# Relational graph network layers with windowed one-hot edge sums and attention

A Trainium2 kernel in raw Bass, and a series of changes to it. Each change is traced through the code, then its result is given.

The kernel sums messages over 212500 edges into 12500 nodes, five times, with dense work between the sums. Edges are taken in `NG` = 208 groups of 1024, as `STEPS` = 52 steps of `SLOTS` = 4 buffers. Pool gathers source rows into `gbuf`, the vector engine (DVE) compares destinations with a 128-node window to make `onehot`, and the tensor engine (PE) multiplies rows by `onehot` into `ps_agg`. In sum 3 the scalar engine (ACT), PE and DVE also compute a `Tanh` attention weight per edge and window. Engines are ordered only by semaphores, several of which get an opening increment so that the first trip passes, and the DVE's own dependences by `dve.drain()` or a semaphore.

## The inputs

The reference program's inputs, by name, type and shape:

~~~text
x: float32 [12500, 32]
src: int32 [212500]
dst: int32 [212500]
edge_type_16: int32 [212500]
edge_type_86: int32 [212500]
edge_weight: float32 [212500]
edge_weight1: float32 [212500, 1]
L0_gnn_weight: float32 [8, 32, 32]
L0_gnn_w_comp: float32 [16, 8]
L1_gnn_W: float32 [3, 32, 32]
L1_gnn_b: float32 [32]
L2_gnn_weight: float32 [16, 32, 32]
L2_gnn_w_comp: float32 [86, 16]
L2_gnn_self_loop_weight: float32 [32, 32]
L2_gnn_A1_w: float32 [32, 32]
L2_gnn_A1_b: float32 [32]
L2_gnn_A2_w: float32 [32, 32]
L2_gnn_A2_b: float32 [32]
L2_gnn_rel_emb: float32 [86, 32]
~~~

## The kernel

This version passes the check below. Parts that the changes do not touch are left out, as marked.

~~~python
from contextlib import ExitStack
import numpy as np
import concourse.bass as bass
from concourse import mybir
from concourse.alu_op_type import AluOpType as ALU
F32 = mybir.dt.float32
I32 = mybir.dt.int32
ACT = mybir.ActivationFunctionType
X_AXIS = mybir.AxisListType.X
P = 128
N = 12500
E = 212500
D = 32
R0, B0 = 16, 8
R2, B2 = 86, 16
NT = (N + P - 1) // P
NPAD = NT * P
TAIL = N - (NT - 1) * P
CH = 8
GROUP = CH * P
NG = (E + GROUP - 1) // GROUP
SLOTS = 4
STEPS = NG // SLOTS
LAST = E - (NG - 1) * GROUP
LP, LC = LAST // CH, LAST % CH
IC = (NG + SLOTS) * CH
WIN = 128
SW = NPAD + WIN
HG = NG // 2
BT = 14
NB = NT // BT
FT = 2 * STEPS
RP = R2 // 2
PAIR = 2 * (D + 1)
ROW2 = PAIR + D
HALF = [(0, 21), (21, 22)]
WB_DMAS = 12
BUILD = [(0, 0, 7), (0, 7, 7), (0, 14, 7), (1, 21, 7), (1, 28, 7), (1, 35, 7), (1, 42, 1)]
NBUILD = len(BUILD)
HALF_DONE = [3, 7]
EPS = 1e-5
FAR = -1.0e6
def gnn_kernel(nc, x, src, dst, et16, et86, ew, ew1, w0, comp0, w1, b1, w2, comp2, selfw,
               a1w, a1b, a2w, a2b, rel, out):
    def scratch(name, shape, dt=F32):
        return nc.dram_tensor(name, shape, dt, kind="Internal").ap()
    table0 = scratch("table0", (NPAD * R0, D))
    table2 = scratch("table2", (NPAD * RP, ROW2))
    nodes = [scratch(f"nodes{i}", (NPAD, D)) for i in range(4)]
    meta_d = scratch("meta_d", (NG, 2), I32)
    ctx = ExitStack()
    with ctx:
        def sb(name, shape, dt=F32):
            return ctx.enter_context(nc.sbuf_tensor(name, shape, dt))
        def sem(name):
            return ctx.enter_context(nc.semaphore(name))
# ... lines 57 to 66 left out
        X = sb("X", [P, NT * D])
        H = sb("H", [P, FT * D])
        O = sb("O", [P, FT * D])
# ... lines 70 to 148 left out
        ps_wide = ctx.enter_context(nc.psum_tensor("ps_wide", [P, 4, 512], F32))
        ps_agg = ctx.enter_context(nc.psum_tensor("ps_agg", [P, 512], F32))
        ps_t = ctx.enter_context(nc.psum_tensor("ps_t", [P, 512], F32))
        ps_z = ctx.enter_context(nc.psum_tensor("ps_z", [P, 512], F32))
        ps_h = ctx.enter_context(nc.psum_tensor("ps_h", [P, 512], F32))
# ... lines 154 to 184 left out
        s_last = sem("last_rows_known")
        s_curr = sem("last_sources_rows_gathered")
        s_w2p = sem("w2_product")
        s_w2c = sem("w2_copied")
        s_ypad = sem("yhat_padding_set")
        s_out = sem("output_written")
        s_carry = sem("waits_carried")
        tile = [{n: sem(f"tile{f}_{n}") for n in ("h_ready", "h_staged", "h_turned", "ht_ready", "made", "copied")}
                for f in range(3)]
        s_t0 = [sem("table0_stored_0"), sem("table0_stored_1")]
        s_t2 = [sem("table2_stored_0"), sem("table2_stored_1")]
        s_round = sem("table2_round_made")
        s_rcopy = sem("table2_round_copied")
        blk = [{n: sem(f"block{e}_{n}") for n in ("staged", "turned", "read", "u_ready", "u_stored")}
               for e in range(5)]
        s_var = [sem(f"variance_ready_{n}") for n in range(4)]
        s_std = [sem(f"deviation_ready_{n}") for n in range(4)]
        s_cst = sem("last_rows_staged")
        s_ct = sem("last_rows_turned")
# ... lines 204 to 210 left out
        s_xt = sem("xhat_turned")
        s_xtc = sem("xhat_turned_copied")
        s_zd = sem("yhat_window_ready")
        s_pp = [sem("products_ready_0"), sem("products_ready_1")]
        s_sc = sem("scores_ready")
        s_att = sem("attention_ready")
        s_msg = sem("messages_ready")
        WIDTH = [D, D, D, ROW2, D]
        CHN = [D + 3, D, D, D, D]
        IDX = [idx_a, idx_h, idx_h, idx_a, idx_h]
        TABLE = [table0, nodes[0], nodes[1], table2, nodes[3]]
        X3 = X[:, :].rearrange("p (t c) -> p t c", c=D)
        def cols(t, i, w):
            return t[:, bass.ds(i * (BT * w), BT * w)]
        def by_tile(a, c=D):
            return a.rearrange("p (t c) -> p t c", c=c)
        def over(a, n):
            return a.unsqueeze(2).to_broadcast([P, a.shape[1], n])
        def carry_wait(eng):
            eng.sem_inc(s_carry, 1)
        def first_then_loop(eng, n):
            yield 0
            with eng.Fori(1, n) as i:
                yield i
        block = ctx.enter_context(nc.Block())
        @block.sync
        def _(sp):
            def edge_array(to, a, done, n=E):
                c0 = (NG - 1) * CH
                sp.dma_start(to[:, 0:c0].rearrange("p (g c) -> p g c", c=CH),
                             a[0:(NG - 1) * GROUP].rearrange("(g p c) -> p g c", p=P, c=CH)).then_inc(done, 16)
                at = (NG - 1) * GROUP
                full, rest = (n - at) // CH, (n - at) % CH
                sp.dma_start(to[0:full, c0:c0 + CH],
                             a[at:at + full * CH].rearrange("(p c) -> p c", c=CH)).then_inc(done, 16)
                sp.dma_start(to[full:full + 1, c0:c0 + rest],
                             a[at + full * CH:n].rearrange("(o c) -> o c", o=1)).then_inc(done, 16)
# ... lines 248 to 257 left out
            for h in range(2):
                rows = HG - h
                sp.dma_start(drow_i[0:rows, h, :],
                             dst[h * HG * GROUP:(h * HG + rows) * GROUP].rearrange("(p n) -> p n", n=GROUP)).then_inc(s_rows, 16)
            sp.dma_start(drow_i[HG - 1:HG, 1, :], dst[E - GROUP:E].rearrange("(p n) -> p n", p=1)).then_inc(s_rows, 16)
            edge_array(dst_i, dst, s_dst)
# ... lines 264 to 282 left out
            with sp.Fori(0, NT // 2) as i:
                for j in range(2):
                    sp.wait_ge(tile[0]["copied"], 2 * i + j + 1)
                    sp.dma_start(table0[bass.ds(i * (2 * P * R0) + j * P * R0, P * R0), :].rearrange("(p r) c -> p (r c)", p=P),
                                 t0buf[:, j, :]).then_inc(s_t0[j], 16)
            sp.wait_ge(s_flag, 1)
            unsorted = sp.value_load(flag_i[0:1, 0:1], min_val=0, max_val=1)
            with sp.If(unsorted > 0):
# ... lines 291 to 294 left out
                sp.dma_start(trow, dst[E - GROUP:E].partition_broadcast(P)).then_inc(s_lrow, 16)
            def store_nodes(e, to, of):
                view = nodes[to].rearrange("(p t) c -> p (t c)", p=P)
                with sp.Fori(0, NB) as i:
                    sp.wait_ge(blk[e]["u_ready"], i + 1)
                    sp.dma_start(view[:, bass.ds(i * (BT * D), BT * D)], of(i)).then_inc(blk[e]["u_stored"], 16)
            store_nodes(0, 0, lambda i: ubuf[:, :])
            sp.wait_ge(sums[0]["all_added"], 1)
            edge_array(idx_a, et86, s_et86)
            store_nodes(1, 1, lambda i: ubuf[:, :])
            store_nodes(2, 2, lambda i: cols(H, i, D))
            with sp.Fori(0, NT) as t:
                for h in range(2):
                    sp.wait_ge(s_rcopy, NBUILD * t + HALF_DONE[h])
                    r0, n = HALF[h]
                    view = table2[bass.ds(t * (P * RP), P * RP), :].rearrange("(p r) c -> p (r c)", p=P)
                    sp.dma_start(view[:, r0 * ROW2:(r0 + n) * ROW2], tbuf[:, h, 0:n * ROW2]).then_inc(s_t2[h], 16)
            store_nodes(3, 3, lambda i: cols(H, i, D))
            sp.wait_ge(blk[4]["u_ready"], NB)
            sp.dma_start(out[0:(NT - 1) * P, :].rearrange("(t p) c -> p t c", p=P), X3[:, 0:NT - 1, :]).then_inc(s_out, 16)
# ... lines 315 to 317 left out
        def _(pool):
            nc.gpsimd.iota(iota_i[:, :], [[1, WIN]], base=0, channel_multiplier=0)
            nc.gpsimd.iota(pcol_i[:, :], [[1, 1]], base=0, channel_multiplier=1).then_inc(s_iota, 1)
            def gather_rows(s):
                q = sums[s]
                with pool.Fori(0, STEPS) as i:
                    for k in range(SLOTS):
                        pool.wait_ge(q["slot_free"], i * SLOTS + k + 1)
                        pool.wait_ge(q["idx_ready"], i * SLOTS + k + 1)
                        carry_wait(pool)
                        for c in range(CH):
                            nc.gpsimd.indirect_dma_start(
                                out=gbuf[:, k, c, 0:WIDTH[s]], out_offset=None, in_=TABLE[s],
                                in_offset=bass.IndirectOffsetOnAxis(ap=ibuf[:, k, c:c + 1], axis=0),
                            ).then_inc(q["gathered"][k], 16)
            for j in range(2):
                pool.wait_ge(s_t0[j], 16 * (NT // 2))
            gather_rows(0)
            pool.wait_ge(s_flag, 1)
            unsorted = pool.value_load(flag_i[0:1, 0:1], min_val=0, max_val=1)
            with pool.If(unsorted > 0):
                with pool.Fori(0, NT) as t:
                    pool.wait_ge(s_lcol, t + 1)
                    carry_wait(pool)
                    nc.gpsimd.indirect_dma_start(
                        out=lsrc_i[:, :], out_offset=None, in_=src.rearrange("(e o) -> e o", o=1),
                        in_offset=bass.IndirectOffsetOnAxis(ap=lcol[:, 0:1], axis=0)).then_inc(s_lgot, 16)
            pool.wait_ge(blk[0]["u_stored"], 16 * NB)
            gather_rows(1)
            pool.wait_ge(blk[1]["u_stored"], 16 * NB)
            gather_rows(2)
            pool.wait_ge(blk[2]["u_stored"], 16 * NB)
            pool.wait_ge(s_last, 1)
            for t in range(NT):
                nc.gpsimd.indirect_dma_start(
                    out=O[:, t * D:(t + 1) * D], out_offset=None, in_=nodes[2],
                    in_offset=bass.IndirectOffsetOnAxis(ap=last_i[:, t:t + 1], axis=0)).then_inc(s_curr, 16)
            for h in range(2):
                pool.wait_ge(s_t2[h], 16 * NT)
            gather_rows(3)
            pool.wait_ge(blk[3]["u_stored"], 16 * NB)
            gather_rows(4)
        @block.scalar
        def _(act):
            def turn_tile(f, t):
                s = tile[f]
                act.wait_ge(s["h_turned"], t + 1)
                nc.scalar.copy(hst[:, :], H[:, bass.ds(t * D, D)]).then_inc(s["h_staged"], 1)
                act.wait_ge(s["h_turned"], t + 2)
                act.wait_ge(s["made"], t + 1)
                nc.scalar.copy(ht[0:D, :], ps_h[0:D, 0:P]).then_inc(s["ht_ready"], 1)
            def roots(n, width):
                return nc.scalar.activation(stat[:, 1:1 + width, :], stat[:, 1:1 + width, :], ACT.Sqrt)
            def lay_out_rows(s, beside=None):
                q = sums[s]
                for k in range(SLOTS):
                    nc.scalar.copy(ibuf[:, k, :], IDX[s][:, k * CH:(k + 1) * CH]).then_inc(q["idx_ready"], 1)
                count = act.alloc_register(f"act_windows_{s}")
                act.reg_mov(count, 0)
                with act.Fori(0, STEPS) as i:
                    for k in range(SLOTS):
                        if s == 3:
                            attention(i, k, count)
                        act.wait_ge(q["gathered"][k], (i + 1) * (16 * CH))
                        nc.scalar.copy(ibuf[:, k, :], IDX[s][:, bass.ds(i * (SLOTS * CH) + (SLOTS + k) * CH, CH)]
                                       ).then_inc(q["idx_ready"], 1)
                    if s == 1:
                        for j in range(2):
                            turn_tile(1, 2 * i + j)
            def attention(i, k, count):
# ... lines 388 to 390 left out
                act.wait_ge(sums[3]["gathered"][k], (i + 1) * (16 * CH))
                nc.scalar.copy(xhat_e[:, :, :].rearrange("p a (b c) -> p (a b) c", c=D), gbuf[:, k, :, PAIR:ROW2]).then_inc(s_xe, 1)
                act.wait_ge(s_xt, g + 1)
                nc.scalar.copy(xhat_t[:, :, :], ps_wide[:, 2, 0:2 * P].rearrange("p (a b) -> p a b", a=2)).then_inc(s_xtc, 1)
                at = act.alloc_register(f"act_at_{k}")
                act.reg_mov(at, start)
                with act.Fori(0, windows) as w:
                    act.reg_add(count, count, 1)
                    n = act.snap(count)
                    a = act.snap(at, min_val=0, max_val=NPAD)
                    act.wait_ge(s_pp[1], n)
                    for c in range(4):
                        last = nc.scalar.copy(zdiag[D * c:D * (c + 1), c, :], big[64:64 + D, bass.ds(a, WIN)])
                    last.then_inc(s_zd, 1)
                    act.wait_ge(s_sc, n + 1)
                    nc.scalar.activation(att[:, :], score[:, :], ACT.Tanh).then_inc(s_att, 1)
                    act.reg_add(at, at, WIN)
                act.free_register(at)
            def stage_blocks(e, norm=None, width=1):
                act.wait_ge(sums[e]["all_added"], 1)
                s = blk[e]
                for i in first_then_loop(act, NB):
                    if not isinstance(i, int):
                        act.wait_ge(s["turned"], i)
                    nc.scalar.copy(stage[0:CHN[e], :], big[0:CHN[e], bass.ds(i * (BT * P), BT * P)]).then_inc(s["staged"], 1)
                    if e == 3:
                        nc.scalar.copy(cst[:, :], cols(O, i, D)).then_inc(s_cst, 1)
                        act.wait_ge(s_ct, i + 1)
                        act.wait_ge(s["turned"], i + 1)
                        nc.scalar.copy(stage[0:D, :], wide[0:D, 0:BT * P]).then_inc(s_ctc, 1)
                        act.wait_ge(s_cz, i + 1)
                    if norm is not None:
                        act.wait_ge(s_var[norm], i + 1)
                        roots(norm, width).then_inc(s_std[norm], 1)
# ... lines 425 to 440 left out
            for t in first_then_loop(act, NT):
                first = isinstance(t, int)
                turn_tile(2, t)
                act.wait_ge(tile[2]["made"], t + 2)
                nc.scalar.copy(big[64:64 + D, bass.ds(t * P, P)], ps_agg[0:D, 0:P])
                nc.scalar.copy(xh[:, :], ps_t[:, 0:D]).then_inc(tile[2]["copied"], 1)
                for r, (h, r0, n) in enumerate(BUILD):
                    half0, half_n = HALF[h]
                    rows = tbuf[:, h, 0:half_n * ROW2].rearrange("p (r c) -> p r c", c=ROW2)
                    if r0 == half0:
                        if not first:
                            act.wait_ge(s_t2[h], t * 16)
                        act.wait_ge(tile[2]["copied"], t + 1)
                        nc.scalar.copy(rows[:, :, PAIR:ROW2], xh[:, :].unsqueeze(1).to_broadcast([P, half_n, D]))
                    act.wait_ge(s_round, t * NBUILD + r + 1)
                    nc.scalar.copy(rows[:, r0 - half0:r0 - half0 + n, 0:PAIR],
                                   ps_wide[:, r % 2, 0:n * PAIR].rearrange("p (r c) -> p r c", c=PAIR)).then_inc(s_rcopy, 1)
            act.sem_inc(s_xtc, 1)
            act.wait_ge(s_idx2, 1)
            lay_out_rows(3)
            stage_blocks(3, 3)
            lay_out_rows(4)
            stage_blocks(4)
        @block.tensor
        def _(pe):
            def turn_tile(f, t):
                s = tile[f]
                pe.wait_ge(s["h_staged"], t + 1)
                nc.tensor.transpose(ps_h[0:D, 0:P], hst[:, :], ident[:, :]).then_inc(s["h_turned"], 1)
                pe.wait_ge(s["ht_ready"], t + 1)
                if f == 2:
                    carry_wait(pe)
            def windows_of_group(s, i, k, count):
                q, g = sums[s], i * SLOTS + k
                windows = pe.value_load(meta[0:1, bass.ds(g * 2 + 1, 1)], min_val=1, max_val=NT)
                if s == 3:
                    pe.wait_ge(s_xe, g + 1)
                    pe.wait_ge(s_xtc, g + 1)
                    for a in range(2):
                        last = nc.tensor.transpose(ps_wide[:, 2, a * P:(a + 1) * P],
                                                   xhat_e[:, a, :], ident[:, :])
                    last.then_inc(s_xt, 1)
                    pe.wait_ge(s_xtc, g + 2)
                    carry_wait(pe)
                with pe.Fori(0, windows) as w:
                    pe.reg_add(count, count, 1)
                    n = pe.snap(count)
                    if s == 3:
                        pe.wait_ge(s_zd, n)
                        pe.wait_ge(s_sc, n)
                        for a in range(2):
                            nc.tensor.matmul(ps_wide[:, a, :], xhat_t[:, a, :],
                                             zdiag[:, :, :].rearrange("p a b -> p (a b)"),
                                             start=True, stop=True).then_inc(s_pp[a], 1)
                        pe.wait_ge(s_msg, n)
                    pe.wait_ge(q["onehot_ready"], n)
                    pe.wait_ge(q["added"], n)
                    for c in range(CH):
                        lhs = msg[:, c, :] if s == 3 else gbuf[:, k, c, 0:CHN[s]]
                        last = nc.tensor.matmul(ps_agg[0:CHN[s], 0:WIN], lhs, onehot[:, c, :],
                                                start=(c == 0), stop=(c == CH - 1))
                    last.then_inc(q["sums_ready"], 1)
            def sum_edges(s):
                count = pe.alloc_register(f"pe_windows_{s}")
                pe.reg_mov(count, 0)
                with pe.Fori(0, STEPS) as i:
                    for k in range(SLOTS):
                        windows_of_group(s, i, k, count)
                    if s == 1:
                        for j in range(2):
                            t = 2 * i + j
                            turn_tile(1, t)
                            pe.wait_ge(tile[1]["copied"], t + 1)
                            nc.tensor.matmul(ps_z[:, 0:D], ht[0:D, :], w02[:, :], start=True, stop=False)
                            nc.tensor.matmul(ps_z[:, 0:D], ones[0:1, :], b1_s[:, :], start=False,
                                             stop=True).then_inc(tile[1]["made"], 1)
            def turn_blocks(e):
                s = blk[e]
                with pe.Fori(0, NB) as i:
                    pe.wait_ge(s["staged"], i + 1)
                    pe.wait_ge(s["read"], i + 1)
                    carry_wait(pe)
                    if e != 2:
                        for k in range(BT):
                            last = nc.tensor.transpose(turned[:, k, 0:CHN[e]], stage[0:CHN[e], k * P:(k + 1) * P],
                                                       ident[0:CHN[e], 0:CHN[e]])
                    if e in (1, 2):
                        for k in range(BT):
                            last = nc.tensor.matmul(zed[:, k, :], stage[0:D, k * P:(k + 1) * P], w1_s[:, e, :],
                                                    start=True, stop=True)
                    last.then_inc(s["turned"], 1)
                    if e == 3:
                        pe.wait_ge(s_cst, i + 1)
                        for k in range(BT):
                            last = nc.tensor.transpose(wide[0:D, k * P:(k + 1) * P], cst[:, k * D:(k + 1) * D], ident[:, :])
                        last.then_inc(s_ct, 1)
                        pe.wait_ge(s_ctc, i + 1)
                        for k in range(BT):
                            last = nc.tensor.matmul(zed[:, k, :], stage[0:D, k * P:(k + 1) * P], self_s[:, :],
                                                    start=True, stop=True)
                        last.then_inc(s_cz, 1)
            for f in range(3):
                pe.sem_inc(tile[f]["h_turned"], 1)
                pe.sem_inc(tile[f]["made"], 1)
            pe.wait_ge(s_wa, 48)
            w0v = w0_s[:, :].rearrange("b (r a o) -> b a r o", a=2, o=D)
# ... lines 547 to 552 left out
            for i in first_then_loop(pe, NT // 2):
                for j in range(2):
                    turn_tile(0, 2 * i + j)
                    if not isinstance(i, int):
                        pe.wait_ge(tile[0]["copied"], 2 * i + j - 1)
                    nc.tensor.matmul(ps_wide[:, j, :], ht[0:D, :], w0f[:, :], start=True, stop=True).then_inc(tile[0]["made"], 1)
            pe.wait_ge(s_flagp, 1)
            nc.tensor.matmul(ps_agg[0:1, 0:1], flag[:, :], ones[:, 0:1], start=True, stop=True).then_inc(s_flags, 1)
            pe.wait_ge(s_wb, 16 * WB_DMAS)
            pe.wait_ge(tile[0]["copied"], NT)
            for r, o0 in enumerate(range(0, D, 5)):
                if r >= 2:
                    pe.wait_ge(s_w2c, r - 1)
                for o in range(o0, min(o0 + 5, D)):
                    last = nc.tensor.matmul(ps_wide[0:D, r % 2, (o - o0) * R2:(o - o0 + 1) * R2], w2_s[:, :, o],
                                            comp2_s[:, :], start=True, stop=True)
                last.then_inc(s_w2p, 1)
# ... lines 570 to 576 left out
            turn_blocks(2)
            for t in first_then_loop(pe, NT):
                first = isinstance(t, int)
                turn_tile(2, t)
                if not first:
                    pe.wait_ge(tile[2]["copied"], t)
                    carry_wait(pe)
                nc.tensor.matmul(ps_agg[0:D, 0:P], a2t[:, :], ht[:, :], start=True, stop=True)
                nc.tensor.matmul(ps_t[:, 0:D], ht[:, :], a1t[:, :], start=True, stop=True).then_inc(tile[2]["made"], 1)
                for r, (h, r0, n) in enumerate(BUILD):
                    if r == 0 and not first:
                        pe.wait_ge(s_rcopy, t * NBUILD)
                    elif r == 1 and not first:
                        pe.wait_ge(s_rcopy, t * NBUILD - 1)
                    elif r >= 2:
                        pe.wait_ge(s_rcopy, t * NBUILD + r - 1)
                    nc.tensor.matmul(ps_wide[:, r % 2, 0:n * PAIR], ht[:, :],
                                     w2f[:, 2 * r0:2 * (r0 + n), :].rearrange("p r c -> p (r c)"),
                                     start=True, stop=True).then_inc(s_round, 1)
            pe.sem_inc(s_pp[1], 1)
            sum_edges(3)
            turn_blocks(3)
            sum_edges(4)
            turn_blocks(4)
        @block.vector
        def _(dve):
            V = nc.vector
            def normalise(n, i):
                xb, hb, cb = by_tile(cols(X, i, D)), by_tile(cols(H, i, D)), by_tile(cent[:, :])
                V.tensor_reduce(stat[:, 0, :], xb, X_AXIS, ALU.add)
                dve.drain()
                V.tensor_scalar(stat[:, 0, :], stat[:, 0, :], 1.0 / D, None, ALU.mult)
                dve.drain()
                V.tensor_tensor(cb, xb, over(stat[:, 0, :], D), ALU.subtract)
                dve.drain()
                V.tensor_tensor(by_tile(sq[:, :]), cb, cb, ALU.mult)
                dve.drain()
                V.tensor_reduce(stat[:, 1, :], by_tile(sq[:, :]), X_AXIS, ALU.add)
                dve.drain()
                V.tensor_scalar(stat[:, 1, :], stat[:, 1, :], 1.0 / D, EPS, ALU.mult, ALU.add).then_inc(s_var[n], 1)
                dve.wait_ge(s_std[n], i + 1)
                V.reciprocal(stat[:, 1:3, :], stat[:, 1:3, :])
                dve.drain()
                V.tensor_tensor(hb, cb, over(stat[:, 1, :], D), ALU.mult)
                dve.drain()
                V.tensor_scalar(hb, hb, 0.0, None, ALU.max)
                dve.drain()
            def sum_edges(s):
                q = sums[s]
                V.memset(big[0:64, 0:SW], 0.0)
                dve.sem_inc(q["slot_free"], SLOTS)
                dve.sem_inc(q["added"], 1)
                if s == 3:
                    dve.sem_inc(s_sc, 1)
                dve.drain()
                count = dve.alloc_register(f"dve_windows_{s}")
                dve.reg_mov(count, 0)
                at = dve.alloc_register(f"dve_at_{s}")
                with dve.Fori(0, STEPS) as i:
                    for k in range(SLOTS):
                        g = i * SLOTS + k
                        start = dve.value_load(meta[0:1, bass.ds(g * 2, 1)], min_val=0, max_val=N - 1)
                        windows = dve.value_load(meta[0:1, bass.ds(g * 2 + 1, 1)], min_val=1, max_val=NT)
                        dve.reg_mov(at, start)
                        V.tensor_copy(cur[:, :], drel[:, bass.ds(g * CH, CH)])
                        if s == 4:
                            dve.drain()
                        dve.wait_ge(q["gathered"][k], (i + 1) * (16 * CH))
                        rows = gbuf[:, k, :, 0:D]
                        if s < 3:
                            by = ew1_s if s == 0 else ew_s
                            V.tensor_tensor(rows, rows, by[:, bass.ds(g * CH, CH)].unsqueeze(2).to_broadcast([P, CH, D]), ALU.mult)
                        if s == 0:
                            V.tensor_copy(gbuf[:, k, :, D], ew_s[:, bass.ds(g * CH, CH)])
                            V.tensor_copy(gbuf[:, k, :, D + 2], lsrc[:, bass.ds(g * CH, CH)])
                        if s == 3:
                            V.tensor_copy(pick[:, :, :], par[:, :, bass.ds(g * CH, CH)].rearrange("p a c -> p c a"))
                            dve.drain()
                            V.tensor_tensor(own[:, :, :], gbuf[:, k, :, 0:PAIR].rearrange("p c (a d) -> p c a d", a=2)[:, :, :, D],
                                            pick[:, :, :], ALU.mult)
                        if s < 4:
                            dve.drain()
                        else:
                            carry_wait(dve)
                        with dve.Fori(0, windows) as w:
                            dve.reg_add(count, count, 1)
                            n = dve.snap(count)
                            a = dve.snap(at, min_val=0, max_val=NPAD)
                            V.tensor_tensor(onehot[:, :, :], iota[:, :].unsqueeze(1).to_broadcast([P, CH, WIN]),
                                            cur[:, :].unsqueeze(2).to_broadcast([P, CH, WIN]),
# ... lines 667 to 675 left out
                            dve.reg_add(at, at, WIN)
                        dve.sem_inc(q["slot_free"], 1)
                    if s == 1:
                        for j in range(2):
                            t = 2 * i + j
                            dve.wait_ge(tile[1]["made"], t + 2)
                            V.tensor_copy(O[:, bass.ds(t * D, D)], ps_z[:, 0:D]).then_inc(tile[1]["copied"], 1)
                dve.drain()
                dve.sem_inc(q["all_added"], 1)
            def attend(k, n):
                dve.drain()
                for a in range(2):
                    dve.wait_ge(s_pp[a], n + 1 if a else n)
                    h = slice(4 * a, 4 * a + 4)
                    V.tensor_tensor(prod[:, h, :], ps_wide[:, a, :].rearrange("p (a b) -> p a b", a=4), onehot[:, h, :], ALU.mult)
                    dve.drain()
                    V.tensor_reduce(raw[:, h], prod[:, h, :], X_AXIS, ALU.add)
                dve.drain()
                V.tensor_tensor(raw[:, :], raw[:, :], own[:, :, 0], ALU.add)
                dve.drain()
                V.tensor_tensor(raw[:, :], raw[:, :], own[:, :, 1], ALU.add)
                dve.drain()
                V.tensor_scalar(score[:, :], raw[:, :], float(1.0 / np.sqrt(D)), 0.0, ALU.mult, ALU.max).then_inc(s_sc, 1)
                dve.wait_ge(s_att, n)
                V.scalar_tensor_tensor(att2[:, :], att[:, :], 0.0, att[:, :], ALU.is_gt, ALU.mult)
                dve.drain()
                V.tensor_tensor(att_p[:, :, :], pick[:, :, :], att2[:, :].unsqueeze(2).to_broadcast([P, CH, 2]), ALU.mult)
                dve.drain()
                V.tensor_tensor(msg2[:, :, :, :], gbuf[:, k, :, 0:PAIR].rearrange("p c (a d) -> p c a d", a=2)[:, :, :, 0:D],
                                att_p[:, :, :].unsqueeze(3).to_broadcast([P, CH, 2, D]), ALU.mult)
                dve.drain()
                V.tensor_tensor(msg[:, :, :], msg2[:, :, 0, :], msg2[:, :, 1, :], ALU.add).then_inc(s_msg, 1)
            V.memset(X[:, (NT - 1) * D:NT * D], 0.0)
            V.memset(comp0_s[:, :, :], 0.0)
            for t in (src_i, idx_a):
                V.memset(t[:, (NG - 1) * CH:IC], 0)
            V.memset(dst_i[:, (NG - 1) * CH:NG * CH], int(FAR))
            V.memset(nxt_i[:, (NG - 1) * CH:NG * CH], int(-2 * FAR))
            for t in (ew_s, two[:, 0, :]):
# ... lines 715 to 753 left out
            dve.drain()
            dve.sem_inc(s_idx, 1)
            for i in first_then_loop(dve, NT // 2):
                for j in range(2):
                    dve.wait_ge(tile[0]["made"], 2 * i + j + 2)
                    if not isinstance(i, int):
                        dve.wait_ge(s_t0[j], i * 16)
                    V.tensor_copy(t0buf[:, j, :], ps_wide[:, j, :]).then_inc(tile[0]["copied"], 1)
            dve.wait_ge(s_dst, 48)
            dve.wait_ge(s_nxt, 48)
            V.tensor_copy(dst_f, dst_i)
            V.tensor_copy(nxt_f, nxt_i)
            dve.drain()
            V.tensor_tensor(tmp_f, dst_f, nxt_f, ALU.is_gt)
            dve.drain()
            V.tensor_reduce(flag[:, :], tmp_f, X_AXIS, ALU.add).then_inc(s_flagp, 1)
            dve.drain()
            V.tensor_tensor(tmp_f, dst_f, nxt_f, ALU.not_equal)
            dve.drain()
            V.tensor_tensor(lsrc, tmp_f, src_i[:, 0:NG * CH], ALU.mult)
            dve.wait_ge(s_meta_r, 32)
            V.tensor_tensor(drel[:, :].rearrange("p (g c) -> p g c", c=CH), dst_f.rearrange("p (g c) -> p g c", c=CH),
                            bounds_b.rearrange("p (g w) -> p g w", w=2)[:, :, 0].unsqueeze(2).to_broadcast([P, NG, CH]),
                            ALU.subtract)
            dve.wait_ge(s_flags, 1)
            V.tensor_scalar(flag_i[:, :], ps_agg[0:1, 0:1], 0.0, None, ALU.is_gt).then_inc(s_flag, 1)
            for r, o0 in enumerate(range(0, D, 5)):
                n = min(5, D - o0)
                dve.wait_ge(s_w2p, r + 1)
                V.tensor_copy(w2f[0:D, :, o0:o0 + n],
                              ps_wide[0:D, r % 2, 0:n * R2].rearrange("p (o r) -> p r o", r=R2)).then_inc(s_w2c, 1)
            dve.wait_ge(s_w2p, 8)
            V.tensor_copy(w2f[:, :, D], ps_z[0:D + 1, 0:R2])
            V.tensor_tensor(w02[:, :], w1_s[:, 0, :], w1_s[:, 2, :], ALU.subtract)
            dve.sem_inc(tile[1]["copied"], 1)
            for e in range(5):
                dve.sem_inc(blk[e]["read"], 1)
            dve.wait_ge(s_ew, 48)
            dve.wait_ge(s_ew1, 48)
# ... lines 793 to 795 left out
            with dve.If(unsorted > 0):
# ... lines 797 to 800 left out
                dve.drain()
                dve.sem_inc(s_lused, 1)
                with dve.Fori(0, NG) as g:
                    V.tensor_scalar(base[:, :], base[:, :], float(E - GROUP), None, ALU.min)
                    V.tensor_copy(node[:, :], pcol[:, :])
                    dve.drain()
                    dve.wait_ge(s_lrow, g * 16 + 16)
                    carry_wait(dve)
                    with dve.Fori(0, NT) as t:
                        V.scalar_tensor_tensor(keyed, trow, node[:, 0:1], key, ALU.is_equal, ALU.mult)
                        dve.drain()
                        V.tensor_reduce(found[:, 0:1], keyed, X_AXIS, ALU.max)
                        dve.drain()
                        V.scalar_tensor_tensor(found[:, 1:2], found[:, 0:1], 0.0, base[:, :], ALU.is_gt, ALU.mult)
# ... lines 815 to 820 left out
                    V.tensor_scalar(base[:, :], base[:, :], float(GROUP), None, ALU.add)
                    dve.drain()
                    dve.sem_inc(s_lused, 1)
                with dve.Fori(0, NT) as t:
                    V.tensor_scalar(lcol[:, :], last_e[:, bass.ds(t, 1)], -1.0, 0.0, ALU.add, ALU.max).then_inc(s_lcol, 1)
                    dve.wait_ge(s_lgot, t * 16 + 16)
                    carry_wait(dve)
                    V.tensor_copy(last_e[:, bass.ds(t, 1)], lsrc_i[:, :])
                    dve.drain()
            for i in first_then_loop(dve, NB):
                xb = by_tile(cols(X, i, D))
                dve.wait_ge(blk[0]["turned"], i + 1)
                V.tensor_tensor(xb, xb, turned[:, :, 0:D], ALU.add)
# ... lines 834 to 840 left out
                dve.drain()
                if not isinstance(i, int):
                    dve.wait_ge(blk[0]["u_stored"], i * 16)
                V.tensor_tensor(by_tile(ubuf[:, :]), by_tile(cols(H, i, D)), over(cols(dinv, i, 1), D),
                                ALU.mult).then_inc(blk[0]["u_ready"], 1)
            dve.sem_inc(tile[1]["h_ready"], 1)
            with dve.If(unsorted > 0):
                V.tensor_copy(last_f[:, :], last_e[:, :])
# ... lines 849 to 878 left out
            with dve.Fori(0, NB) as i:
# ... lines 880 to 884 left out
                dve.drain()
                V.scalar_tensor_tensor(xb, by_tile(sq[:, :]), 0.0, xb, ALU.max, ALU.add)
                dve.drain()
                normalise(2, i)
                dve.sem_inc(blk[2]["u_ready"], 1)
            dve.sem_inc(tile[2]["h_ready"], 1)
            sum_edges(3)
            V.tensor_scalar(mask[:, :], deg[:, :], 0.0, None, ALU.is_gt)
            dve.wait_ge(s_curr, 16 * NT)
            dve.drain()
            with dve.Fori(0, NB) as i:
                xb = by_tile(cols(X, i, D))
                dve.wait_ge(s_cz, i + 1)
# ... lines 898 to 905 left out
                normalise(3, i)
                dve.sem_inc(blk[3]["u_ready"], 1)
            sum_edges(4)
            V.tensor_scalar(mask[:, :], deg[:, :], 1.0, None, ALU.max)
# ... lines 910 to 919 left out
INS = ["x", "src", "dst", "edge_type_16", "edge_type_86", "edge_weight", "edge_weight1", "L0_gnn_weight",
       "L0_gnn_w_comp", "L1_gnn_W", "L1_gnn_b", "L2_gnn_weight", "L2_gnn_w_comp", "L2_gnn_self_loop_weight",
       "L2_gnn_A1_w", "L2_gnn_A1_b", "L2_gnn_A2_w", "L2_gnn_A2_b", "L2_gnn_rel_emb"]
def kernel(**inputs):
# ... lines 924 to 927 left out
    for name in INS:
        a = np.ascontiguousarray(inputs[name])
        arrays[f"in_{name}"] = a
        args.append(nc.dram_tensor(f"in_{name}", a.shape, mybir.dt.from_np(a.dtype), kind="ExternalInput").ap())
    out = nc.dram_tensor("out", (N, D), F32, kind="ExternalOutput").ap()
# ... lines 933 to 936 left out
~~~

## The check

Each version is built for the chip and then run in the instruction-level simulator with its race detector on. The run must end, and the outputs must be finite and agree with the reference within bounds. A version can fail by a data race (a PSUM bank conflict among them), a semaphore race, a deadlock, NaN or inf, wrong values, a read of memory that it has not written, or a refusal by the build. The simulator fills memory that was never written with NaN and refuses most reads of bytes that still belong to an earlier tile.

## Change 1, to the kernel above

~~~diff
--- before.py
+++ after.py
@@ -683,7 +683,6 @@
                 dve.drain()
                 dve.sem_inc(q["all_added"], 1)
             def attend(k, n):
-                dve.drain()
                 for a in range(2):
                     dve.wait_ge(s_pp[a], n + 1 if a else n)
                     h = slice(4 * a, 4 * a + 4)
~~~

The change removes the `dve.drain()` that opens `attend`, so the function begins with its wait on `s_pp[0]`. Two things are to be checked: whether the write of `onehot` just before `attend` is complete when the multiply into `prod` reads it, and whether `own` and `pick`, written before the window loop, are complete when `attend` reads them.

`V.tensor_tensor(onehot[:, :, :], ...)` and the multiply into `prod[:, h, :]` are both DVE instructions. With the drain gone, `dve.wait_ge(s_pp[a], n + 1 if a else n)` with `a` = 0 is what opens `attend`. The PE raises `s_pp[0]` with the matmul of `xhat_t` and `zdiag`, for which it waits on `s_zd` and `s_sc`; its `pe.wait_ge(q["onehot_ready"], n)` comes only afterwards. So `s_pp[0]` at `n` says nothing about `onehot` of window `n`. The Trainium skill's page "VectorE: DVE Perf Modes" states that the gap after a DVE op does not make a same-engine read after write safe, so the place in the queue gives no order either. The first multiply, `h` = 0 to 3, reads 512 of the 1024 columns just written with nothing that says they are complete.

`pick` is followed by its own drain before `own` is computed, and for `s == 3` the branch `if s < 4:` drains again before the window loop. Both are complete at every entry to `attend`. The read of `onehot` remains a data race from the first window on.

Verdict: it fails with a data race.

Result: the version failed with a data race.

~~~text
RaceCondition: Single-core race (core 0)
READ(onehot) without proper synchronization with prior op WRITE(onehot) which is DVE instruction #4090, but this READ is only synchronized with DVE instructions through #4089.
Prior Instruction I-4681 : DVE TensorTensor out=[dt.float32@onehot_set:[[1024, 128], [1, 1024]]] in=[dt.float32@iota_set:[[128, 128], [0, 8], [1, 128]], dt.float32@cur_set:[[8, 128], [1, 8], [0, 128]]] op=AluOpType.is_equal  update:S[sum3_onehot_ready]++1
Current Instruction I-4683 : DVE TensorTensor wait:S[products_ready_0]>=R[DVE_DVE_dve_windows_3_snap_4677] out=[dt.float32@prod_set:[[1024, 128], [1, 512]]] in=[dt.float32@ps_wide_set:[[2048, 128], [1, 512]], dt.float32@onehot_set:[[1024, 128], [1, 512]]] op=AluOpType.mult 
~~~

## Change 2, to the kernel above

~~~diff
--- before.py
+++ after.py
@@ -402,7 +402,7 @@
                     for c in range(4):
                         last = nc.scalar.copy(zdiag[D * c:D * (c + 1), c, :], big[64:64 + D, bass.ds(a, WIN)])
                     last.then_inc(s_zd, 1)
-                    act.wait_ge(s_sc, n + 1)
+                    act.wait_ge(s_sc, n)
                     nc.scalar.activation(att[:, :], score[:, :], ACT.Tanh).then_inc(s_att, 1)
                     act.reg_add(at, at, WIN)
                 act.free_register(at)
@@ -683,7 +683,6 @@
                 dve.drain()
                 dve.sem_inc(q["all_added"], 1)
             def attend(k, n):
-                dve.drain()
                 for a in range(2):
                     dve.wait_ge(s_pp[a], n + 1 if a else n)
                     h = slice(4 * a, 4 * a + 4)
~~~

The change lowers the scalar engine's wait before the `Tanh` activation from `n + 1` to `n` on `s_sc`, and removes the drain that opens `attend`. Two things are to be checked: whether the multiply into `prod` reads a completed `onehot`, and whether `s_sc` at `n` means that `score` of window `n` has been written.

The matmul that raises `s_pp[0]` waits for `s_zd` and `s_sc`, and the PE looks at `onehot_ready` only after it. With the drain gone, nothing orders the multiply into `prod` after the DVE's own write of `onehot`. That is a data race, at a point that needs window 1's matmul to be finished.

`dve.sem_inc(s_sc, 1)` in `sum_edges(3)` puts `s_sc` at 1, and the write of `score` for window `n` takes it from `n` to `n + 1`. In window 1, ACT passes `act.wait_ge(s_pp[1], n)` on the PE's opening increment, fills `zdiag`, raises `s_zd` to 1 and asks for `s_sc` at 1, which is already there.

`Tanh` is next on ACT and reads `score`. The write for that window is at the end of a chain from `s_zd` through the matmul, both `s_pp` counts, `prod` and `raw`. The multiply needs `s_zd` and `s_sc` at 1 and a whole matmul on top, so `Tanh` is met before it. It reads `score` while that memory has never been written.

Verdict: it reads memory that it has not written, or goes out of bounds.

Result: the version read memory that it had not written, or went out of bounds.

~~~text
RuntimeError: Attempt to read data for sbuf tensor score (id: 25) accessed memory that's uninitialized
~~~

## Change 3, to the kernel above

~~~diff
--- before.py
+++ after.py
@@ -639,8 +639,6 @@
                         windows = dve.value_load(meta[0:1, bass.ds(g * 2 + 1, 1)], min_val=1, max_val=NT)
                         dve.reg_mov(at, start)
                         V.tensor_copy(cur[:, :], drel[:, bass.ds(g * CH, CH)])
-                        if s == 4:
-                            dve.drain()
                         dve.wait_ge(q["gathered"][k], (i + 1) * (16 * CH))
                         rows = gbuf[:, k, :, 0:D]
                         if s < 3:
@@ -654,10 +652,7 @@
                             dve.drain()
                             V.tensor_tensor(own[:, :, :], gbuf[:, k, :, 0:PAIR].rearrange("p c (a d) -> p c a d", a=2)[:, :, :, D],
                                             pick[:, :, :], ALU.mult)
-                        if s < 4:
-                            dve.drain()
-                        else:
-                            carry_wait(dve)
+                        dve.drain()
                         with dve.Fori(0, windows) as w:
                             dve.reg_add(count, count, 1)
                             n = dve.snap(count)
~~~

The change removes the drain after the copy into `cur` for `s == 4`, and has every sum run a drain before the window loop where `s == 4` had `carry_wait(dve)`. Two things are to be checked: whether `cur` is complete when the `onehot` comparison reads it, and whether the tensor engine's reads of `gbuf` for `s == 4` stay ordered after the wait on `q["gathered"][k]`.

For `s == 4` the conditions `s < 3`, `s == 0` and `s == 3` are all false. Between `V.tensor_copy(cur[:, :], drel[:, bass.ds(g * CH, CH)])` and the window loop there are now the wait on `q["gathered"][k]` and the unconditional `dve.drain()`. The comparison into `onehot` is the first DVE operation of the loop body that reads `cur`, and it comes after that drain. One drain behind the copy is what the read needs, so the copy into `cur` is complete in every window.

Slot `k` of step `i` takes `CH` = 8 gathers of 16 each, and the wait asks for `(i + 1) * (16 * CH)`, that is 128 per step. Pool's gathers for step `i + 1` need `slot_free` at `4(i + 1) + k + 1`. The opening 4 plus one per finished slot gives that only when slot `k` of step `i` is released, so the count cannot be filled by later gathers. The DVE makes `onehot` behind this wait, and the PE reads `gbuf[:, k, c, 0:CHN[s]]` behind `pe.wait_ge(q["onehot_ready"], n)`. The rows have landed before the PE reads them.

Verdict: it passes the check.

Result: the version passed the check.
